# A change to a kernel

A Trainium2 kernel in raw Bass. Each change is traced through the code before it is run; then its result is given, and at the end why.

## The inputs

From the reference program:

~~~python
kernel_name = 'mk_gnn_preln_d4_gnn_r64_a08bd0'
~~~

The reference program's inputs, by name, type and shape:

~~~text
x: float32 [50000, 128]
src: int32 [12500]
dst: int32 [12500]
L0_gnn_W: float32 [128, 128]
L0_gnn_source_scorer: float32 [8, 1, 16]
L0_gnn_target_scorer: float32 [8, 1, 16]
L1_gnn_ctx: float32 [1, 64]
L1_gnn_W1: float32 [128, 128]
L1_gnn_b1: float32 [128]
L1_gnn_W2: float32 [128, 128]
L1_gnn_b2: float32 [128]
L1_gnn_Wg: float32 [64, 128]
L1_gnn_bg: float32 [128]
L1_gnn_Wb: float32 [64, 128]
L2_gnn_W_msg1: float32 [256, 128]
L2_gnn_b_msg1: float32 [128]
L2_gnn_W_msg2: float32 [128, 128]
L2_gnn_b_msg2: float32 [128]
L2_gnn_W_upd1: float32 [256, 128]
L2_gnn_b_upd1: float32 [128]
L2_gnn_W_upd2: float32 [128, 128]
L2_gnn_b_upd2: float32 [128]
L3_gnn_W1: float32 [128, 256]
L3_gnn_b1: float32 [256]
L3_gnn_W2: float32 [256, 128]
L3_gnn_b2: float32 [128]
~~~

## The kernel

This version passes the check below. Parts that the changes do not touch are left out, as marked.

~~~python
import concourse.bass as bass
from concourse import mybir
from contextlib import ExitStack, contextmanager
from collections import namedtuple
def gnn_four_layers(nc, T, out):
    f32, i32, bf16 = mybir.dt.float32, mybir.dt.int32, mybir.dt.bfloat16
    ALU = mybir.AluOpType
    ACT = mybir.ActivationFunctionType
    AX = mybir.AxisListType
    x_in, src_in, dst_in = T["x"], T["src"], T["dst"]
    N, D = x_in.shape
    E = src_in.shape[0]
    H, F = T["L0_gnn_source_scorer"].shape[0], T["L0_gnn_source_scorer"].shape[2]
    P = 125
    TG = 4
    GR = P * TG
    NT, NG = E // P, E // GR
    ND = N // GR
    J = N // H
    NJ = J // P
    GPN = D // F
    GW = D + 2 * H
    FW = H + D
    MW = D + H + 1
# ... lines 25 to 31 left out
    slot_of = dram("slot_of", (N, 1), i32)
# ... lines 33 to 46 left out
    def rows(t):
        return t.rearrange("(n p t) d -> n p t d", p=P, t=TG)
    CUTS = ((0, 112), (112, P))
    DONE = 16 * len(CUTS)
    def move(eng, tile, view, sem, store=False):
        for a, z in CUTS:
            if store:
                eng.dma_start(view[a:z], tile[a:z]).then_inc(sem, 16)
            else:
                eng.dma_start(tile[a:z], view[a:z]).then_inc(sem, 16)
    def gather(gp, dst, table, index, limit, sem):
        gp.indirect_dma_start(dst, None, table, bass.IndirectOffsetOnAxis(index, 0), bounds_check=limit,
                              oob_is_err=False).then_inc(sem, 16)
    top = ExitStack()
    with top:
        def sb(name, shape, dt=f32, ctx=top):
            return ctx.enter_context(nc.sbuf_tensor(name, shape, dt))
# ... lines 64 to 76 left out
        w_feat = sb("w_feat", [128, H, GW])
        w1 = sb("w1", [128, D])
        w2g = sb("w2g", [128, D])
        wm1 = sb("wm1", [128, 2, D])
        wm2 = sb("wm2", [128, D])
        wu1 = sb("wu1", [128, 2, D])
        wu2 = sb("wu2", [128, D])
        w31 = sb("w31", [128, 2 * D])
        w32 = sb("w32", [128, 2, D])
        b1_col = sb("b1_col", [128, 1])
        bm1_col = sb("bm1_col", [128, 1])
        bu1_col = sb("bu1_col", [128, 1])
        b31_col = sb("b31_col", [128, 2])
# ... lines 90 to 92 left out
        BIAS_OUT1, BIAS_M2, BIAS_U2, BIAS_32 = range(4)
# ... lines 94 to 96 left out
        idx = sb("idx", [128, 6, NT], i32)
        SRC, DST, LAST, SLOT, SRC_SLOT, DST_SLOT = range(6)
# ... lines 99 to 105 left out
        psum = top.enter_context(nc.psum_tensor("psum", [128, 8, 512], f32))
# ... lines 107 to 147 left out
                def load(dst, src):
                    n_w[0] += 16
                    sp.dma_start(dst, src).then_inc(s_w, 16)
# ... lines 151 to 212 left out
                def step(ins):
                    steps[0] += 1
                    ins.then_inc(s_v, 1)
                    v.wait_ge(s_v, steps[0])
# ... lines 217 to 271 left out
        C = 20
        def counters(ctx, prefix, names):
            names = (names + " hold").split()
            return namedtuple("Counters", names)(*[sem(f"{prefix}_{n}", ctx) for n in names])
        def dma_counters(ctx, name, n):
            return [sem(f"{name}{b}", ctx) for b in range(n)]
        def start(eng, s, *dma):
            for one in s:
                eng.sem_inc(one, C)
            for many in dma:
                for one in many:
                    eng.sem_inc(one, DONE)
        def before(k):
            return DONE * k + DONE
        def landed(k):
            return DONE * k + 2 * DONE
        def count_one(gp, dst, table, sem):
            gather(gp, dst, table, nowhere[0:P, :], table.shape[0] - 1, sem)
        SL = 5
        SI = NG // SL
        assert NG % SL == 0 and ND % SL == 0
        def in_order(eng, turn, groups=NG):
            with eng.Fori(0, groups // SL) as i:
                for b in range(SL):
                    turn(i, b, SL * i + b)
        def staggered(eng, step, most, groups=NG):
            def run(i, t, turn=None):
                def late(k):
                    c, b = divmod(t - k, SL)
                    if turn is None or 0 <= SL * (turn + c) + b < groups:
                        yield i + c, b, SL * (i + c) + b
# ... lines 303 to 314 left out
        def reused(n):
            return n - SL + 1 + C
# ... lines 317 to 327 left out
        def ln_power(gp, ln, s, k):
            gp.wait_ge(s.var, k + 1 + C)
            gp.sem_inc(s.order, 1)
            gp.tensor_tensor(ln.rstd[0:P, :], ln.var[0:P, :], neghalf[0:P, :], ALU.pow).then_inc(s.rstd, 1)
        def ln_apply(v, x, ln, scale, xn, done):
            for t in range(TG):
                last = v.tensor_scalar(xn[0:P, t, :], x[0:P, t, :], ln.mv[0:P, t, 0:1], scale[0:P, t:t + 1],
                                       ALU.subtract, ALU.mult)
            last.then_inc(done, 1)
        TV = TG // 2
        def ln_apply_first(v, x, ln, xn, done, shifted):
            v.scalar_tensor_tensor(ln.shift[0:P, TV:TG], ln.mv[0:P, TV:TG, 0], -1.0, ln.rstd[0:P, TV:TG],
                                   ALU.mult, ALU.mult).then_inc(shifted, 1)
            for t in range(TV):
                last = v.tensor_scalar(xn[0:P, t, :], x[0:P, t, :], ln.mv[0:P, t, 0:1], ln.rstd[0:P, t:t + 1],
                                       ALU.subtract, ALU.mult)
            last.then_inc(done, 1)
        def ln_apply_rest(act, x, ln, xn, done):
            for t in range(TV, TG):
                last = act.activation(xn[0:P, t, :], x[0:P, t, :], ACT.Identity, bias=ln.shift[0:P, t:t + 1],
                                      scale=ln.rstd[0:P, t:t + 1])
            last.then_inc(done, 1)
        def ln_buffers(ctx, name, n):
            st = sb(f"{name}_st", [128, n, TG, 6], ctx=ctx)
            mv = sb(f"{name}_mv", [128, n, TG, 2], ctx=ctx)
            var = sb(f"{name}_var", [128, n, TG], ctx=ctx)
            rstd = sb(f"{name}_rstd", [128, n, TG], ctx=ctx)
            shift = sb(f"{name}_shift", [128, n, TG], ctx=ctx)
            Norm = namedtuple("Norm", "st mv var rstd shift")
            return [Norm(st[:, b], mv[:, b], var[:, b], rstd[:, b], shift[:, b]) for b in range(n)]
        def transposes(pe, ps, x):
            for t in range(TG):
                last = pe.transpose(ps[:, t * P:(t + 1) * P], x[0:P, t, :], ident[0:P, 0:P])
            return last
        def rows_times(pe, ps, cols, w, start=True, stop=True):
            for t in range(TG):
                last = pe.matmul(ps[0:P, t * D:(t + 1) * D], cols[:, t * P:(t + 1) * P], w, start=start,
                                 stop=start or (stop and t == TG - 1))
            return last
        def bias_rows(pe, ps, which):
            pe.matmul(ps[0:P, :], ones3[:, 0:P], bias_parts[:, which, :], start=True, stop=False)
        def flat(x):
# ... lines 370 to 379 stand in the diff
            hT = sb("f_hT", [128, L, GR], ctx=ctx)
# ... lines 381 to 387 stand in the diff
            d_tgt = dma_counters(ctx, "f_targets_stored", 2)
            d_map, d_xs, d_xst = sem("f_map_written", ctx), sem("f_xsrc_gathered", ctx), sem("f_xsrc_stored", ctx)
            xv = x_in.rearrange("(h j) d -> j h d", h=H)
# ... lines 391 to 453 stand in the diff
                            act.activation(
                                tab[0:P, j, :, 4 * q:4 * q + 4].rearrange("p g h -> p h g"),
                                ps[:, :, D + H:GW], ACT.Copy).then_inc(s.feat, 1)
                            act.activation(
                                tgt[0:P, j, :, 4 * q:4 * q + 4].rearrange("p g h -> p h g"),
                                ps[:, :, D:D + H], ACT.Copy).then_inc(s.score, 1)
                            if q == 1:
                                act.wait_ge(s.feat, 2 * n + 2 + C)
# ... lines 462 to 488 stand in the diff
                K = 3
                LAYERS = 2 if taps else 3
                KU = 2 if taps else 4
                R = 5
                NI = groups // L
                TASKS, PRODUCTS = K * L, LAYERS * L
                assert groups % L == 0 and PRODUCTS % R == 0 and PRODUCTS % 2 == 0 and L >= 5
                res = sb(prefix + "_res", [128, L, TG, D], ctx=ctx)
                ln = ln_buffers(ctx, prefix, L)
                xn = sb(prefix + "_xn", [128, L, TG, D], ctx=ctx)
                hT = sb(prefix + "_hT", [128, 2, GR], ctx=ctx)
                uT = sb(prefix + "_uT", [128, R, 2, GR], ctx=ctx)
                hid = sb(prefix + "_hid", [128, L, TG, D], ctx=ctx) if taps else None
                if map_reads:
                    cur = sb(prefix + "_cur", [128, L, 2, TG], i32, ctx=ctx)
# ... lines 504 to 506 left out
                d_x = dma_counters(ctx, prefix + "_x_loaded", L)
                d_out = dma_counters(ctx, prefix + "_out_stored", L)
# ... lines 509 to 601 left out
                def _(pe):
# ... lines 603 to 605 left out
                    with pe.Fori(0, NI) as i:
                        for t in range(PRODUCTS + 2):
# ... lines 608 to 619 left out
                            if t >= 2:
# ... lines 621 to 631 left out
                                if taps and k == 0:
                                    pe.wait_ge(s.hid, L * i + r - 1 + C)
                                    for c in range(TG):
                                        last = pe.transpose(bank(6 + r % 2)[0:P, c * D:(c + 1) * D],
# ... lines 636 to 638 left out
                def _(act):
                    FUNC = ((ACT.Identity, b1_col), (ACT.Silu, bu1_col), (ACT.Relu, b31_col))
                    with act.Fori(0, NI) as i:
                        for t in range(-1, TASKS + 4):
                            if 0 <= t - 1 < PRODUCTS:
                                c = t - 1
                                f, bias = FUNC[c // L]
                                for half in range(halves(c)):
                                    act.wait_ge(s.u, col_of(i, c, half) + 1 + C)
                                    act.activation(uT[:, c % R, half, :], col_bank(c, half)[:, 0:GR],
                                                   f, bias=bias[:, half:half + 1]).then_inc(s.uT, 1)
                            if 0 <= t < PRODUCTS:
                                act.wait_ge(s.tr, row_of(i, t) + 1 + C)
                                act.activation(hT[:, t % 2, :], bank(t % 2)[:, 0:GR], ACT.Relu).then_inc(s.hT, 1)
                            if t + 1 < TASKS:
                                q = t + 1
                                act.wait_ge(s.shift, norm_of(i, q) + 1 + C)
                                if taps:
                                    act.wait_ge(d_xn[q % L], before(K * i + q // L))
                                ln_apply_rest(act, res[:, q % L], ln[q % L], xn[:, q % L], s.xa)
                            if taps and 0 <= t - 3 < L:
                                b = t - 3
                                act.wait_ge(s.htr, L * i + b + 1 + C)
                                act.wait_ge(d_hid[b], before(i))
                                act.activation(flat(hid[0:P, b]), bank(6 + b % 2)[0:P], ACT.Copy).then_inc(s.hid, 1)
                            if dst is not None and 0 <= t - 4 - 2 * L < L:
                                b = t - 4 - 2 * L
                                act.wait_ge(s.res, row_of(i, 2 * L + b) + 1 + C)
# ... lines 667 to 786 stand in the diff
                in_order(sp, lambda i, b, n: chain.load(sp, i, b, n), groups)
                chain.stored(sp)
            @blk.vector
            def _(v):
                chain.begin(v)
                def step(late):
                    chain.norms(v, late)
                    chain.residuals(v, late)
                    chain.leaky(v, late)
                staggered(v, step, CHAIN, groups)
            @blk.gpsimd
            def _(gp):
                staggered(gp, lambda late: chain.powers(gp, late), CHAIN, groups)
# ... lines 800 to 804 left out
                def step(late):
                    chain.evacuations(act, late)
                    chain.norms_rest(act, late)
# ... lines 808 to 814 left out
        def run_sums(pe, ps, m, sel):
            for t in range(TG):
                last = pe.matmul(ps[:, t * P:(t + 1) * P], m[0:P, t, :], sel[0:P, t * P:(t + 1) * P],
                                 start=True, stop=True)
            return last
        def run_carry(v, ps, sums, s, b, n, tiles=range(TG)):
            for t in tiles:
                before_it = sums[:, b, t * P - 1:t * P] if t else sums[:, (b - 1) % SL, GR - 1:GR]
                v.wait_ge(s.sum, TG * n + t + 1 + C)
                v.scalar_tensor_tensor(sums[:, b, t * P:(t + 1) * P],
                                       same_bc[:, bass.ds(GR * n + t * P, P)], before_it,
                                       ps[:, t * P:(t + 1) * P], ALU.mult, ALU.add).then_inc(s.sum, 1)
        def stage_indices(gp, cur, which, s, n, k=1):
            gp.tensor_copy(cur, idx[0:P, which, tiles(n)]).then_inc(s.cur, 1)
            gp.wait_ge(s.cur, k * (n + 1) + C)
            gp.sem_inc(s.order, 1)
        with phase() as ctx:
            fs = sb("a_fs", [128, SL, TG, FW], ctx=ctx)
            fd = sb("a_fd", [128, SL, TG, H], ctx=ctx)
            xd = sb("a_xd", [128, SL, TG, D], ctx=ctx)
            cur = sb("a_cur", [128, SL, 2, TG], i32, ctx=ctx)
# ... lines 836 to 847 left out
            ln = ln_buffers(ctx, "a", SL)
            s = counters(ctx, "a", "cur order z zn ez el w msg ones sel selc tot1 totc rw agg x1 deg dv dvs dvl st mv var rstd sc g1n g1")
            d_fs = dma_counters(ctx, "a_fs", SL)
            d_fd = dma_counters(ctx, "a_fd", SL)
            d_xd = dma_counters(ctx, "a_xd", SL)
# ... lines 853 to 859 stand in the diff
                def step(late):
# ... lines 861 to 882 stand in the diff
                start(v, s)
                for one in (*d_x1, *d_g1):
                    v.sem_inc(one, DONE)
                v.memset(msg[:, :, :, D + H:MW], 1.0).then_inc(s.ones, 1)
                v.memset(tot[:, :, :, :], 0.0).then_inc(s.ones, 1)
                v.wait_ge(s.ones, 2 + C)
                chain.begin(v)
                def step(late):
# ... lines 891 to 897 stand in the diff
                        v.wait_ge(s.dvl, n + 1 + C)
                        v.tensor_copy(dinv_last[0:P, tiles(n)], deg[0:P, b]).then_inc(s.dvs, 1)
                        v.wait_ge(s.rstd, n + 1 + C)
                        v.tensor_tensor(sc[0:P, b], ln[b].rstd[0:P], deg[0:P, b], ALU.mult).then_inc(s.sc, 1)
                        v.wait_ge(s.sc, n + 1 + C)
                        ln_apply(v, xd[:, b], ln[b], sc[:, b], agg[:, b], s.g1n)
                    for i, b, n in late(0):
# ... lines 905 to 909 left out
                        v.tensor_tensor(z[0:P, b], fs[0:P, b, :, 0:H], fd[0:P, b], ALU.add).then_inc(s.z, 1)
                        v.wait_ge(s.z, n + 1 + C)
                        v.tensor_scalar(zn[0:P, b], z[0:P, b], 0.0, None, ALU.min).then_inc(s.zn, 1)
                    for i, b, n in late(1):
                        v.wait_ge(s.totc, TG * (n + 1) + C)
                        v.reciprocal(rw[0:P, b], tot[0:P, b, :, D:D + H]).then_inc(s.rw, 1)
                        v.tensor_scalar(deg[0:P, b], tot[0:P, b, :, D + H], 1.0, 1.0, ALU.add, ALU.max).then_inc(s.deg, 1)
                        v.wait_ge(s.rw, n + 1 + C)
                        v.wait_ge(d_g1[b], before(i))
                        v.tensor_tensor(agg[0:P, b].rearrange("p t (h f) -> p t h f", f=F),
                                        tot[0:P, b, :, 0:D].rearrange("p t (h f) -> p t h f", f=F),
                                        rw[0:P, b].unsqueeze(3).broadcast_to((P, TG, H, F)), ALU.mult).then_inc(s.agg, 1)
                    for i, b, n in late(0):
                        v.wait_ge(s.ez, n + 1 + C)
                        v.tensor_scalar(ez[0:P, b], ez[0:P, b], 1.0, 0.2, ALU.subtract, ALU.mult).then_inc(s.el, 1)
                        v.wait_ge(s.el, 2 * n + 1 + C)
# ... lines 926 to 932 stand in the diff
                        v.tensor_tensor(msg[0:P, b, :, 0:D].rearrange("p t (h f) -> p t h f", f=F),
                                        fs[0:P, b, :, H:FW].rearrange("p t (h f) -> p t h f", f=F),
                                        msg[0:P, b, :, D:D + H].unsqueeze(3).broadcast_to((P, TG, H, F)), ALU.mult).then_inc(s.msg, 1)
                    for i, b, n in late(1):
                        v.wait_ge(s.x1, n + 1 + C)
                        ln_stats(v, xd[:, b], ln[b], s, n)
                staggered(v, step, CHAIN)
            @blk.scalar
            def _(act):
                def step(late):
                    chain.evacuations(act, late)
# ... lines 944 to 950 stand in the diff
                        act.wait_ge(s.el, 2 * n + 2 + C)
                        act.activation(msg[0:P, b, :, D:D + H], z[0:P, b], ACT.Exp).then_inc(s.w, 1)
                        for t in range(TG):
                            act.wait_ge(s.tot1, TG * n + t + 1 + C)
                            act.activation(tot[0:P, b, t, :], bank(t % 2)[0:P, 0:MW], ACT.Copy).then_inc(s.totc, 1)
                    chain.norms_rest(act, late)
                staggered(act, step, CHAIN)
            @blk.tensor
            def _(pe):
                def step(late):
                    chain.products(pe, late)
                    for i, b, n in late(0):
# ... lines 963 to 965 left out
                        for t in range(TG):
                            ps = bank(t % 2)[0:P, 0:MW]
                            pe.wait_ge(s.totc, TG * n + t - 1 + C)
                            pe.matmul(ps, sel[0:P, t * P:(t + 1) * P], msg[0:P, b, t, :], start=True, stop=False)
                            pe.wait_ge(s.totc, TG * n + t + C)
                            prev = tot[0:P, b, t - 1, :] if t else tot[0:P, (b - 1) % SL, TG - 1, :]
                            pe.matmul(ps, selc[0:P, t * P:(t + 1) * P], prev, start=False, stop=True).then_inc(s.tot1, 1)
                staggered(pe, step, CHAIN)
            @blk.sync
            def _(sp):
# ... lines 976 to 986 stand in the diff
                    sp.wait_ge(d_g1[b], before(SI))
        def convolution(prefix, first, nb_view, self_view, over_tab, x_view, out_views):
            with phase() as ctx:
                hs = sb(prefix + "_hs", [128, SL, TG, D], ctx=ctx)
                gd = sb(prefix + "_gd", [128, SL, TG, D], ctx=ctx)
                xd = None if first else sb(prefix + "_xd", [128, SL, TG, D], ctx=ctx)
# ... lines 993 to 995 left out
                cur = sb(prefix + "_cur", [128, SL, TG], i32, ctx=ctx)
# ... lines 997 to 999 left out
                ln = ln_buffers(ctx, prefix, SL)
                s = counters(ctx, prefix, "cur order sel m ps sum rows u dl leaky o st mv var rstd x")
                d_hs = dma_counters(ctx, prefix + "_hs", SL)
                d_gd = dma_counters(ctx, prefix + "_gd", SL)
                d_xd = dma_counters(ctx, prefix + "_xd", SL)
# ... lines 1005 to 1007 left out
                PS_OUT = SL
                blk = ctx.enter_context(nc.Block())
                @blk.sync
                def _(sp):
                    def turn(i, b, n):
                        sp.wait_ge(s.m, reused(n))
                        move(sp, hs[:, b], nb_view[n], d_hs[b])
                        move(sp, gd[:, b], self_view[n], d_gd[b])
                        if not first:
                            sp.wait_ge(s.u, TG * (n - SL + 1) + C)
                            move(sp, xd[:, b], x_view[n], d_xd[b])
# ... lines 1019 to 1140 left out
                    def step(late):
                        for i, b, n in late(0):
                            sp.wait_ge(s.trs, reused(n))
                            move(sp, hs[:, b], hsv[n], d_hs[b])
                        for i, b, n in late(2):
                            sp.wait_ge(d_x3[b], before(i))
                            move(sp, xd[:, b], xdv[n], d_xd[b])
# ... lines 1148 to 1254 left out
        def isomorphism_layer():
            with phase() as ctx:
# ... lines 1257 to 1272 left out
                PS_SUM, PS_H, PS_OUT = 0, 2, 4
# ... lines 1274 to 1276 left out
                    def turn(i, b, n):
                        sp.wait_ge(s.m, reused(n))
                        move(sp, hs[:, b], hsv[n], d_hs[b])
                        move(sp, gd[:, b], gdv[n], d_gd[b])
                        sp.wait_ge(d_out[b], 16 * TG * i + 16)
                        move(sp, xd[:, b], xdv[n], d_xd[b])
# ... lines 1283 to 1354 left out
                    def turn(i, b, n):
                        for half in range(2):
                            act.wait_ge(s.rows, reused(n))
                            act.wait_ge(s.u, 2 * n + half + 1 + C)
                            act.activation(hT[:, b, half, :], bank(PS_H + half)[:, 0:GR], ACT.Relu,
                                           bias=b31_col[:, half:half + 1]).then_inc(s.h, 1)
# ... lines 1361 to 1385 left out
~~~

## The check

Each version is built for the chip and then run in the instruction-level simulator with its race detector on. The run must end, and the outputs must be finite and agree with the reference within bounds. A version can fail by a data race, a semaphore race, a deadlock, NaN or inf, wrong values, a read of memory that it has not written, or a refusal by the build. The simulator fills memory that was never written with NaN and refuses most reads of bytes that still belong to an earlier tile.

## Change 1, to the kernel above

~~~diff
--- before.py
+++ after.py
@@ -370,10 +370,123 @@
             return x.rearrange("p t d -> p (t d)")
         def bank(b):
             return psum[:, b, :]
+        LAYERS = range(3)
+        CHAIN = 2 * len(LAYERS)
+        def node_chain(ctx, prefix, first, groups, banks):
+            xin = sb(prefix + "_xin", [128, SL, TG, D], ctx=ctx)
+            res = sb(prefix + "_res", [128, SL, TG, D], ctx=ctx)
+            xn = sb(prefix + "_xn", [128, len(LAYERS), TG, D], ctx=ctx)
+            hT = sb(prefix + "_hT", [128, len(LAYERS), GR], ctx=ctx)
+            uT = sb(prefix + "_uT", [128, 4, GR], ctx=ctx)
+            ln = [ln_buffers(ctx, f"{prefix}{k}", SL) for k in LAYERS]
+            s = [counters(ctx, f"{prefix}{k}", "st mv var rstd order shift xn xa tr hT u uT leaky rows res") for k in LAYERS]
+            d_x = dma_counters(ctx, prefix + "_x_loaded", SL)
+            d_out = dma_counters(ctx, prefix + "_out_stored", SL)
+            src, dst = rows(x_in), rows(out)
+            W_COL = ((w1[:, :],), (wu1[:, 0, :],), (w31[:, 0:D], w31[:, D:2 * D]))
+            W_ROW = ((w2g[:, :],), (wu2[:, :],), (w32[:, 0, :], w32[:, 1, :]))
+            BIAS = (BIAS_OUT1, BIAS_U2, BIAS_32)
+            FUNC = ((ACT.Identity, b1_col), (ACT.Silu, bu1_col), (ACT.Relu, b31_col))
+            TR, COL, ROW = banks
+            def rows_in(k, b):
+                return xin[:, b] if k == 0 else res[:, b]
+            def load(sp, i, b, n):
+                sp.wait_ge(s[0].res, reused(n))
+                move(sp, xin[:, b], src[n + first], d_x[b])
+            def stored(sp):
+                for b in range(SL):
+                    sp.wait_ge(d_out[b], before(groups // SL))
+            def begin(v):
+                for k in LAYERS:
+                    start(v, s[k])
+                for one in (*d_x, *d_out):
+                    v.sem_inc(one, DONE)
+            def norms(v, late):
+                for k in LAYERS:
+                    for i, b, n in late(2 * k + 1):
+                        v.wait_ge(s[k].rstd, n + 1 + C)
+                        v.wait_ge(s[k].tr, n + C)
+                        ln_apply_first(v, rows_in(k, b), ln[k][b], xn[:, k], s[k].xn, s[k].shift)
+                for i, b, n in late(0):
+                    v.wait_ge(d_x[b], landed(i))
+                    ln_stats(v, xin[:, b], ln[0][b], s[0], n)
+            def residuals(v, late):
+                for k in LAYERS:
+                    for i, b, n in late(2 * k + 2):
+                        v.wait_ge(s[k].rows, n + 1 + C)
+                        if k == 0:
+                            v.wait_ge(d_out[b], before(i))
+                        v.tensor_tensor(flat(res[0:P, b]), flat(rows_in(k, b)[0:P]), bank(ROW[k])[0:P],
+                                        ALU.add).then_inc(s[k].res, 1)
+                        if k + 1 < len(LAYERS):
+                            v.wait_ge(s[k].res, n + 1 + C)
+                            ln_stats(v, res[:, b], ln[k + 1][b], s[k + 1], n)
+            def leaky(v, late):
+                for i, b, n in late(1):
+                    v.wait_ge(s[0].uT, n + 1 + C)
+                    v.scalar_tensor_tensor(uT[:, 0, :], uT[:, 0, :], 0.2, uT[:, 0, :], ALU.mult, ALU.max).then_inc(s[0].leaky, 1)
+            def powers(gp, late, lag=0):
+                for k in LAYERS:
+                    for i, b, n in late(2 * k + lag):
+                        ln_power(gp, ln[k][b], s[k], n)
+            def free(pe, late, uses, banks, me, counter):
+                for u, (k, half, per_group) in enumerate(uses):
+                    if banks[u] == banks[me]:
+                        for i, b, n in late(2 * k + (1 if u < me else 2)):
+                            pe.wait_ge(counter[k], per_group * n + half + 1 + C)
+            TR_USES = [(k, 0, 1) for k in LAYERS]
+            COL_USES = [(k, half, len(W_COL[k])) for k in LAYERS for half in range(len(W_COL[k]))]
+            def products(pe, late):
+                for k in LAYERS:
+                    for i, b, n in late(2 * k + 1):
+                        pe.wait_ge(s[k].xn, n + 1 + C)
+                        pe.wait_ge(s[k].xa, n + 1 + C)
+                        free(pe, late, TR_USES, TR, k, [one.hT for one in s])
+                        transposes(pe, bank(TR[k]), xn[:, k]).then_inc(s[k].tr, 1)
+                for u, (k, half, per_group) in enumerate(COL_USES):
+                    for i, b, n in late(2 * k + 1):
+                        pe.wait_ge(s[k].hT, n + 1 + C)
+                        free(pe, late, COL_USES, COL, u, [one.uT for one in s])
+                        pe.matmul(bank(COL[u])[:, 0:GR], W_COL[k][half], hT[:, k, :], start=True, stop=True).then_inc(s[k].u, 1)
+                for k in LAYERS:
+                    for i, b, n in late(2 * k + 1):
+                        pe.wait_ge(s[k].uT, len(W_COL[k]) * (n + 1) + C)
+                        if k == 0:
+                            pe.wait_ge(s[0].leaky, n + 1 + C)
+                        pe.wait_ge(s[k].res, n + C)
+                        bias_rows(pe, bank(ROW[k]), BIAS[k])
+                        for half, w in enumerate(W_ROW[k]):
+                            last = rows_times(pe, bank(ROW[k]), uT[:, k + half], w, start=False,
+                                              stop=half == len(W_ROW[k]) - 1)
+                        last.then_inc(s[k].rows, 1)
+            def evacuations(act, late):
+                for k in LAYERS:
+                    for i, b, n in late(2 * k + 1):
+                        act.wait_ge(s[k].tr, n + 1 + C)
+                        act.activation(hT[:, k, :], bank(TR[k])[:, 0:GR], ACT.Relu).then_inc(s[k].hT, 1)
+                for u, (k, half, per_group) in enumerate(COL_USES):
+                    for i, b, n in late(2 * k + 1):
+                        f, bias = FUNC[k]
+                        act.wait_ge(s[k].u, per_group * n + half + 1 + C)
+                        act.activation(uT[:, k + half, :], bank(COL[u])[:, 0:GR], f, bias=bias[:, half:half + 1]).then_inc(s[k].uT, 1)
+                for i, b, n in late(CHAIN):
+                    act.wait_ge(s[2].res, n + 1 + C)
+                    move(act, res[:, b], dst[n + first], d_out[b], store=True)
+            def norms_rest(act, late):
+                for k in LAYERS:
+                    for i, b, n in late(2 * k):
+                        act.wait_ge(s[k].shift, n + 1 + C)
+                        ln_apply_rest(act, rows_in(k, b), ln[k][b], xn[:, k], s[k].xa)
+            Chain = namedtuple("Chain", "load stored begin norms residuals leaky powers products evacuations norms_rest")
+            return Chain(load, stored, begin, norms, residuals, leaky, powers, products, evacuations, norms_rest)
+        WITH_FEATURES, WITH_ATTENTION, ALONE = 0, NG, 2 * NG
         with phase() as ctx:
             L = 4
-            NI = NJ // 2
-            assert NI == NG
+            UNITS = NJ * 2
+            assert UNITS // L == NG
+            def late_units(late, u, k):
+                for i, b, n in late(0 if u >= k else 1):
+                    yield n, (u - k) % L, L * n + (u - k) % L
             xr = sb("f_x", [128, L, TG, D], ctx=ctx)
             ln = ln_buffers(ctx, "f", L)
             xn = sb("f_xn", [128, L, TG, D], ctx=ctx)
@@ -381,7 +494,8 @@
             tab = sb("f_tab", [128, 2, GPN, FW], ctx=ctx)
             tgt = sb("f_tgt", [128, 2, GPN, H], ctx=ctx)
             xs = sb("f_xs", [128, TG, D], ctx=ctx)
-            cur = sb("f_cur", [128, 4, TG], i32, ctx=ctx)
+            cur_src = sb("f_cur_src", [128, TG], i32, ctx=ctx)
+            cur_map = sb("f_cur_map", [128, 2, TG], i32, ctx=ctx)
             s = counters(ctx, "f", "st mv var rstd order xn tr hT mm feat score cur")
             d_x = dma_counters(ctx, "f_x_loaded", L)
             d_tab = dma_counters(ctx, "f_table_stored", 2)
@@ -391,63 +505,78 @@
             tabv = feat_tab.rearrange("(j g) c -> j g c", g=GPN)
             tgtv = tgt_tab.rearrange("(j g) h -> j g h", g=GPN)
             xsv = slots(xsrc_d)
+            chain = node_chain(ctx, "o", WITH_FEATURES, NG, banks=((3, 3, 3), (4, 4, 4, 4), (5, 6, 7)))
+            PS_TR, PS_F = 0, 1
             blk = ctx.enter_context(nc.Block())
             @blk.sync
             def _(sp):
-                with sp.Fori(0, NI) as i:
+                def turn(i, lane, n):
+                    chain.load(sp, i, lane, n)
                     for b in range(L):
                         j, q = b // 2, b % 2
-                        sp.wait_ge(s.xn, L * i + b + 1 - L + C)
-                        move(sp, xr[:, b], xv[bass.ds((2 * i + j) * P, P), 4 * q:4 * q + 4, :], d_x[b])
-                    sp.wait_ge(d_xs, 16 * TG * (i + 1))
-                    move(sp, xs, xsv[i], d_xst, store=True)
+                        sp.wait_ge(s.xn, L * n + b + 1 - L + C)
+                        move(sp, xr[:, b], xv[bass.ds((2 * n + j) * P, P), 4 * q:4 * q + 4, :], d_x[b])
+                    sp.wait_ge(d_xs, 16 * TG * (n + 1))
+                    move(sp, xs, xsv[n], d_xst, store=True)
+                in_order(sp, turn)
+                chain.stored(sp)
                 for b in range(2):
-                    sp.wait_ge(d_tab[b], before(NI))
-                    sp.wait_ge(d_tgt[b], before(NI))
-                sp.wait_ge(d_xst, before(NI))
+                    sp.wait_ge(d_tab[b], before(NG))
+                    sp.wait_ge(d_tgt[b], before(NG))
+                sp.wait_ge(d_xst, before(NG))
             @blk.vector
             def _(v):
                 start(v, s, d_x, d_tab, d_tgt, [d_xst])
-                with v.Fori(0, NI) as i:
-                    for b in range(L):
-                        v.wait_ge(d_x[b], landed(i))
-                        ln_stats(v, xr[:, b], ln[b], s, L * i + b)
-                    for b in range(L):
-                        v.wait_ge(s.rstd, L * i + b + 1 + C)
-                        v.wait_ge(s.tr, L * i + b + 1 - L + C)
-                        ln_apply(v, xr[:, b], ln[b], ln[b].rstd, xn[:, b], s.xn)
+                chain.begin(v)
+                def step(late):
+                    for u in range(L):
+                        for i, b, n in late_units(late, u, 2):
+                            v.wait_ge(s.rstd, n + 1 + C)
+                            v.wait_ge(s.tr, n + 1 - L + C)
+                            ln_apply(v, xr[:, b], ln[b], ln[b].rstd, xn[:, b], s.xn)
+                        for i, b, n in late_units(late, u, 0):
+                            v.wait_ge(d_x[b], landed(i))
+                            ln_stats(v, xr[:, b], ln[b], s, n)
+                        if u < 3:
+                            (chain.norms, chain.residuals, chain.leaky)[u](v, late)
+                staggered(v, step, CHAIN)
             @blk.tensor
             def _(pe):
-                with pe.Fori(0, NI) as i:
-                    for b in range(L + 1):
-                        if b < L:
-                            pe.wait_ge(s.xn, L * i + b + 1 + C)
-                            pe.wait_ge(s.hT, L * i + b - 1 + C)
-                            transposes(pe, bank(b % 2), xn[:, b]).then_inc(s.tr, 1)
-                        if b >= 1:
-                            n, q = L * i + b - 1, (b - 1) % 2
+                def step(late):
+                    for u in range(L):
+                        for i, b, n in late_units(late, u, 0):
+                            pe.wait_ge(s.xn, n + 1 + C)
+                            pe.wait_ge(s.hT, n + C)
+                            transposes(pe, bank(PS_TR), xn[:, b]).then_inc(s.tr, 1)
+                        if u == 1:
+                            chain.products(pe, late)
+                        for i, b, n in late_units(late, u, 1):
+                            q = b % 2
                             pe.wait_ge(s.hT, n + 1 + C)
-                            pe.wait_ge(s.score, n - 1 + C)
+                            pe.wait_ge(s.score, n + C)
                             for h in range(4):
-                                last = pe.matmul(psum[0:P, 2 + 2 * q + h // 2, h % 2 * 256:h % 2 * 256 + GW],
-                                                 hT[:, b - 1, h * P:(h + 1) * P], w_feat[:, 4 * q + h, :],
+                                last = pe.matmul(psum[0:P, PS_F + h // 2, h % 2 * 256:h % 2 * 256 + GW],
+                                                 hT[:, b, h * P:(h + 1) * P], w_feat[:, 4 * q + h, :],
                                                  start=True, stop=True)
                             last.then_inc(s.mm, 1)
+                staggered(pe, step, CHAIN)
             @blk.scalar
             def _(act):
-                with act.Fori(0, NI) as i:
-                    for b in range(L + 1):
-                        if b < L:
-                            act.wait_ge(s.tr, L * i + b + 1 + C)
-                            act.wait_ge(s.mm, L * i + b + 1 - L + C)
-                            act.activation(hT[:, b, :], bank(b % 2)[:, 0:GR], ACT.Relu).then_inc(s.hT, 1)
-                        if b >= 1:
-                            n, j, q = L * i + b - 1, (b - 1) // 2, (b - 1) % 2
+                def step(late):
+                    for u in range(L):
+                        for i, b, n in late_units(late, u, 0):
+                            act.wait_ge(s.tr, n + 1 + C)
+                            act.wait_ge(s.mm, n + 1 - L + C)
+                            act.activation(hT[:, b, :], bank(PS_TR)[:, 0:GR], ACT.Relu).then_inc(s.hT, 1)
+                        if u == 1:
+                            chain.evacuations(act, late)
+                        for i, b, n in late_units(late, u, 1):
+                            j, q = b // 2, b % 2
                             if q == 0:
                                 act.wait_ge(d_tab[j], before(i))
                                 act.wait_ge(d_tgt[j], before(i))
                             act.wait_ge(s.mm, n + 1 + C)
-                            ps = psum[0:P, 2 + 2 * q:4 + 2 * q, :].rearrange("p a (h c) -> p (a h) c", h=2)
+                            ps = psum[0:P, PS_F:PS_F + 2, :].rearrange("p a (h c) -> p (a h) c", h=2)
                             act.activation(
                                 tab[0:P, j, :, H:FW].rearrange("p g (h f) -> p h g f", f=F)[:, 4 * q:4 * q + 4],
                                 ps[:, :, 0:D].rearrange("p h (g f) -> p h g f", f=F), ACT.Copy).then_inc(s.feat, 1)
@@ -462,27 +591,38 @@
                                 act.wait_ge(s.score, n + 1 + C)
                                 move(act, tab[:, j], tabv[bass.ds((2 * i + j) * P, P), :, :], d_tab[j], store=True)
                                 move(act, tgt[:, j], tgtv[bass.ds((2 * i + j) * P, P), :, :], d_tgt[j], store=True)
+                    chain.norms_rest(act, late)
+                staggered(act, step, CHAIN)
             @blk.gpsimd
             def _(gp):
+                def step(late):
+                    for u in range(L):
+                        for i, b, n in late_units(late, u, 0):
+                            if b == 0:
+                                gp.wait_ge(d_xst, before(i))
+                                gp.sem_inc(s.order, 1)
+                                gp.tensor_copy(cur_src[0:P, :], idx[0:P, SRC, bass.ds(TG * i, TG)]).then_inc(s.cur, 1)
+                                gp.wait_ge(s.cur, 2 * i + 1 + C)
+                                gp.sem_inc(s.order, 1)
+                            if b == 2:
+                                gp.wait_ge(d_map, 16 * TG * i + 16)
+                                gp.sem_inc(s.order, 1)
+                                gp.tensor_copy(cur_map[0:P, :, :], idx[0:P, LAST:SLOT + 1, bass.ds(TG * i, TG)]).then_inc(s.cur, 1)
+                                gp.wait_ge(s.cur, 2 * i + 2 + C)
+                                gp.sem_inc(s.order, 1)
+                            for t in range(2 * b % TG, 2 * b % TG + 2):
+                                if b < 2:
+                                    gather(gp, xs[0:P, t, :], x_in, cur_src[0:P, t:t + 1], N - 1, d_xs)
+                                else:
+                                    gp.indirect_dma_start(slot_of, bass.IndirectOffsetOnAxis(cur_map[0:P, 0, t:t + 1], 0),
+                                                          cur_map[0:P, 1, t:t + 1], None, bounds_check=N - 1,
+                                                          oob_is_err=False).then_inc(d_map, 16)
+                        for i, b, n in late_units(late, u, 1):
+                            ln_power(gp, ln[b], s, n)
+                    chain.powers(gp, late)
                 count_one(gp, xs[0:P, 0, :], x_in, d_map)
-                with gp.Fori(0, NI) as i:
-                    gp.wait_ge(d_xst, before(i))
-                    gp.sem_inc(s.order, 1)
-                    gp.wait_ge(d_map, 16 * TG * i + 16)
-                    gp.sem_inc(s.order, 1)
-                    gp.tensor_copy(cur[0:P, :, :], idx[0:P, 0:4, bass.ds(TG * i, TG)]).then_inc(s.cur, 1)
-                    gp.wait_ge(s.cur, i + 1 + C)
-                    gp.sem_inc(s.order, 1)
-                    for t in range(TG):
-                        gather(gp, xs[0:P, t, :], x_in, cur[0:P, SRC, t:t + 1], N - 1, d_xs)
-                        if t % 2 == 1:
-                            ln_power(gp, ln[t // 2], s, L * i + t // 2)
-                    for t in range(TG):
-                        gp.indirect_dma_start(slot_of, bass.IndirectOffsetOnAxis(cur[0:P, LAST, t:t + 1], 0),
-                                              cur[0:P, SLOT, t:t + 1], None, bounds_check=N - 1,
-                                              oob_is_err=False).then_inc(d_map, 16)
-                        if t % 2 == 1:
-                            ln_power(gp, ln[2 + t // 2], s, L * i + 2 + t // 2)
+                gp.wait_ge(d_map, 16)
+                staggered(gp, step, CHAIN)
                 gp.wait_ge(d_map, 16 * TG * NG + 16)
         def row_chain(prefix, src, groups, L, dst=None, taps=None, map_reads=False):
             with phase() as ctx:
@@ -667,120 +807,9 @@
                                 move(act, res[:, b], dst[L * i + b], d_out[b], store=True)
         row_chain("e", slots(xsrc_d), NG, 5, taps=[slots(xn0_src), slots(xn2_src), slots(xn3_src), slots(hid_src)],
                   map_reads=True)
-        LAYERS = range(3)
-        CHAIN = 2 * len(LAYERS)
-        def node_chain(ctx, prefix, first, groups, banks):
-            xin = sb(prefix + "_xin", [128, SL, TG, D], ctx=ctx)
-            res = sb(prefix + "_res", [128, SL, TG, D], ctx=ctx)
-            xn = sb(prefix + "_xn", [128, len(LAYERS), TG, D], ctx=ctx)
-            hT = sb(prefix + "_hT", [128, len(LAYERS), GR], ctx=ctx)
-            uT = sb(prefix + "_uT", [128, 4, GR], ctx=ctx)
-            ln = [ln_buffers(ctx, f"{prefix}{k}", SL) for k in LAYERS]
-            s = [counters(ctx, f"{prefix}{k}", "st mv var rstd order shift xn xa tr hT u uT leaky rows res") for k in LAYERS]
-            d_x = dma_counters(ctx, prefix + "_x_loaded", SL)
-            d_out = dma_counters(ctx, prefix + "_out_stored", SL)
-            src, dst = rows(x_in), rows(out)
-            W_COL = ((w1[:, :],), (wu1[:, 0, :],), (w31[:, 0:D], w31[:, D:2 * D]))
-            W_ROW = ((w2g[:, :],), (wu2[:, :],), (w32[:, 0, :], w32[:, 1, :]))
-            BIAS = (BIAS_OUT1, BIAS_U2, BIAS_32)
-            FUNC = ((ACT.Identity, b1_col), (ACT.Silu, bu1_col), (ACT.Relu, b31_col))
-            TR, COL, ROW = banks
-            def rows_in(k, b):
-                return xin[:, b] if k == 0 else res[:, b]
-            def load(sp, i, b, n):
-                sp.wait_ge(s[0].res, reused(n))
-                move(sp, xin[:, b], src[n + first], d_x[b])
-            def stored(sp):
-                for b in range(SL):
-                    sp.wait_ge(d_out[b], before(groups // SL))
-            def begin(v):
-                for k in LAYERS:
-                    start(v, s[k])
-                for one in (*d_x, *d_out):
-                    v.sem_inc(one, DONE)
-            def norms(v, late):
-                for k in LAYERS:
-                    for i, b, n in late(2 * k + 1):
-                        v.wait_ge(s[k].rstd, n + 1 + C)
-                        v.wait_ge(s[k].tr, n + C)
-                        ln_apply_first(v, rows_in(k, b), ln[k][b], xn[:, k], s[k].xn, s[k].shift)
-                for i, b, n in late(0):
-                    v.wait_ge(d_x[b], landed(i))
-                    ln_stats(v, xin[:, b], ln[0][b], s[0], n)
-            def residuals(v, late):
-                for k in LAYERS:
-                    for i, b, n in late(2 * k + 2):
-                        v.wait_ge(s[k].rows, n + 1 + C)
-                        if k == 0:
-                            v.wait_ge(d_out[b], before(i))
-                        v.tensor_tensor(flat(res[0:P, b]), flat(rows_in(k, b)[0:P]), bank(ROW[k])[0:P],
-                                        ALU.add).then_inc(s[k].res, 1)
-                        if k + 1 < len(LAYERS):
-                            v.wait_ge(s[k].res, n + 1 + C)
-                            ln_stats(v, res[:, b], ln[k + 1][b], s[k + 1], n)
-            def leaky(v, late):
-                for i, b, n in late(1):
-                    v.wait_ge(s[0].uT, n + 1 + C)
-                    v.scalar_tensor_tensor(uT[:, 0, :], uT[:, 0, :], 0.2, uT[:, 0, :], ALU.mult, ALU.max).then_inc(s[0].leaky, 1)
-            def powers(gp, late, lag=0):
-                for k in LAYERS:
-                    for i, b, n in late(2 * k + lag):
-                        ln_power(gp, ln[k][b], s[k], n)
-            def free(pe, late, uses, banks, me, counter):
-                for u, (k, half, per_group) in enumerate(uses):
-                    if banks[u] == banks[me]:
-                        for i, b, n in late(2 * k + (1 if u < me else 2)):
-                            pe.wait_ge(counter[k], per_group * n + half + 1 + C)
-            TR_USES = [(k, 0, 1) for k in LAYERS]
-            COL_USES = [(k, half, len(W_COL[k])) for k in LAYERS for half in range(len(W_COL[k]))]
-            def products(pe, late):
-                for k in LAYERS:
-                    for i, b, n in late(2 * k + 1):
-                        pe.wait_ge(s[k].xn, n + 1 + C)
-                        pe.wait_ge(s[k].xa, n + 1 + C)
-                        free(pe, late, TR_USES, TR, k, [one.hT for one in s])
-                        transposes(pe, bank(TR[k]), xn[:, k]).then_inc(s[k].tr, 1)
-                for u, (k, half, per_group) in enumerate(COL_USES):
-                    for i, b, n in late(2 * k + 1):
-                        pe.wait_ge(s[k].hT, n + 1 + C)
-                        free(pe, late, COL_USES, COL, u, [one.uT for one in s])
-                        pe.matmul(bank(COL[u])[:, 0:GR], W_COL[k][half], hT[:, k, :], start=True, stop=True).then_inc(s[k].u, 1)
-                for k in LAYERS:
-                    for i, b, n in late(2 * k + 1):
-                        pe.wait_ge(s[k].uT, len(W_COL[k]) * (n + 1) + C)
-                        if k == 0:
-                            pe.wait_ge(s[0].leaky, n + 1 + C)
-                        pe.wait_ge(s[k].res, n + C)
-                        bias_rows(pe, bank(ROW[k]), BIAS[k])
-                        for half, w in enumerate(W_ROW[k]):
-                            last = rows_times(pe, bank(ROW[k]), uT[:, k + half], w, start=False,
-                                              stop=half == len(W_ROW[k]) - 1)
-                        last.then_inc(s[k].rows, 1)
-            def evacuations(act, late):
-                for k in LAYERS:
-                    for i, b, n in late(2 * k + 1):
-                        act.wait_ge(s[k].tr, n + 1 + C)
-                        act.activation(hT[:, k, :], bank(TR[k])[:, 0:GR], ACT.Relu).then_inc(s[k].hT, 1)
-                for u, (k, half, per_group) in enumerate(COL_USES):
-                    for i, b, n in late(2 * k + 1):
-                        f, bias = FUNC[k]
-                        act.wait_ge(s[k].u, per_group * n + half + 1 + C)
-                        act.activation(uT[:, k + half, :], bank(COL[u])[:, 0:GR], f, bias=bias[:, half:half + 1]).then_inc(s[k].uT, 1)
-                for i, b, n in late(CHAIN):
-                    act.wait_ge(s[2].res, n + 1 + C)
-                    move(act, res[:, b], dst[n + first], d_out[b], store=True)
-            def norms_rest(act, late):
-                for k in LAYERS:
-                    for i, b, n in late(2 * k):
-                        act.wait_ge(s[k].shift, n + 1 + C)
-                        ln_apply_rest(act, rows_in(k, b), ln[k][b], xn[:, k], s[k].xa)
-            Chain = namedtuple("Chain", "load stored begin norms residuals leaky powers products evacuations norms_rest")
-            return Chain(load, stored, begin, norms, residuals, leaky, powers, products, evacuations, norms_rest)
-        GROUPS_A = (0, NG)
-        GROUPS_ALONE = (NG, ND)
         with phase() as ctx:
-            groups = GROUPS_ALONE[1] - GROUPS_ALONE[0]
-            chain = node_chain(ctx, "n", GROUPS_ALONE[0], groups, banks=((0, 1, 0), (2, 3, 2, 3), (4, 5, 6)))
+            groups = ND - ALONE
+            chain = node_chain(ctx, "n", ALONE, groups, banks=((0, 1, 0), (2, 3, 2, 3), (4, 5, 6)))
             blk = ctx.enter_context(nc.Block())
             @blk.sync
             def _(sp):
@@ -853,7 +882,7 @@
             d_x1 = dma_counters(ctx, "a_x1_stored", SL)
             d_g1 = dma_counters(ctx, "a_g1_stored", SL)
             x1v, t1v = slots(x1_dst), slots(tab1)
-            chain = node_chain(ctx, "o", GROUPS_A[0], NG, banks=((2, 3, 2), (4, 4, 4, 4), (5, 6, 7)))
+            chain = node_chain(ctx, "q", WITH_ATTENTION, NG, banks=((2, 2, 2), (3, 4, 3, 4), (5, 6, 7)))
             blk = ctx.enter_context(nc.Block())
             @blk.gpsimd
             def _(gp):
@@ -861,22 +890,26 @@
                     for i, b, n in late(0):
                         gp.wait_ge(s.msg, reused(n))
                         gp.sem_inc(s.order, 1)
-                        gp.wait_ge(d_x1[b], before(i))
+                        gp.wait_ge(d_xd[b], 16 * TG * i + 16)
                         gp.sem_inc(s.order, 1)
                         stage_indices(gp, cur[0:P, b], slice(SRC, DST + 1), s, n)
                         for t in range(TG):
                             gather(gp, fs[0:P, b, t, :], feat_tab, cur[0:P, b, 0, t:t + 1], N - 1, d_fs[b])
-                    chain.powers(gp, late, lag=1)
-                    for i, b, n in late(0):
                         for t in range(TG):
                             gather(gp, fd[0:P, b, t, :], tgt_tab, cur[0:P, b, 1, t:t + 1], N - 1, d_fd[b])
+                        gp.wait_ge(d_x1[b], before(i))
+                        gp.sem_inc(s.order, 1)
                         for t in range(TG):
                             gather(gp, xd[0:P, b, t, :], x_in, cur[0:P, b, 1, t:t + 1], N - 1, d_xd[b])
-                    for i, b, n in late(2):
+                    chain.powers(gp, late)
+                    for i, b, n in late(3):
                         gp.wait_ge(s.deg, n + 1 + C)
                         gp.sem_inc(s.order, 1)
                         gp.tensor_tensor(dv[0:P, b], deg[0:P, b], neghalf[0:P, :], ALU.pow).then_inc(s.dv, 1)
                         ln_power(gp, ln[b], s, n)
+                for b in range(SL):
+                    count_one(gp, xd[0:P, b, 0, :], x_in, d_xd[b])
+                    gp.wait_ge(d_xd[b], 16)
                 staggered(gp, step, CHAIN)
             @blk.vector
             def _(v):
@@ -891,7 +924,7 @@
                     chain.norms(v, late)
                     chain.residuals(v, late)
                     chain.leaky(v, late)
-                    for i, b, n in late(3):
+                    for i, b, n in late(4):
                         v.wait_ge(s.dv, n + 1 + C)
                         v.tensor_copy(dinv[0:P, tiles(n)], dv[0:P, b]).then_inc(s.dvs, 1)
                         v.tensor_tensor(deg[0:P, b], dv[0:P, b], islast[0:P, tiles(n)], ALU.mult).then_inc(s.dvl, 1)
@@ -926,7 +959,7 @@
                         v.scalar_tensor_tensor(z[0:P, b], z[0:P, b], 0.0, ez[0:P, b], ALU.max, ALU.add).then_inc(s.el, 1)
                     for i, b, n in late(1):
                         v.wait_ge(s.agg, n + 1 + C)
-                        v.wait_ge(d_xd[b], 16 * TG * (i + 1))
+                        v.wait_ge(d_xd[b], 16 * TG * (i + 1) + 16)
                         v.tensor_tensor(flat(xd[0:P, b]), flat(xd[0:P, b]), flat(agg[0:P, b]), ALU.add).then_inc(s.x1, 1)
                     for i, b, n in late(0):
                         v.wait_ge(s.w, n + 1 + C)
@@ -944,7 +977,7 @@
                     for i, b, n in late(0):
                         act.wait_ge(s.zn, n + 1 + C)
                         act.activation(ez[0:P, b], zn[0:P, b], ACT.Exp).then_inc(s.ez, 1)
-                    for i, b, n in late(3):
+                    for i, b, n in late(4):
                         act.wait_ge(s.g1n, n + 1 + C)
                         act.activation(flat(agg[0:P, b]), flat(agg[0:P, b]), ACT.Relu).then_inc(s.g1, 1)
                     for i, b, n in late(0):
@@ -976,11 +1009,11 @@
                 def step(late):
                     for i, b, n in late(0):
                         chain.load(sp, i, b, n)
-                    for i, b, n in late(3):
+                    for i, b, n in late(4):
                         sp.wait_ge(s.g1, n + 1 + C)
                         move(sp, xd[:, b], x1v[n], d_x1[b], store=True)
                         move(sp, agg[:, b], t1v[n], d_g1[b], store=True)
-                staggered(sp, step, 3)
+                staggered(sp, step, 4)
                 chain.stored(sp)
                 for b in range(SL):
                     sp.wait_ge(d_x1[b], before(SI))
~~~

### Trace

1. The hunks in order.
 - `node_chain`, `LAYERS` and `CHAIN` (6) move above the feature phase, text unchanged; `WITH_FEATURES, WITH_ATTENTION, ALONE` = 0, NG, 2*NG appear; `late_units` appears; `NI = NJ // 2` becomes `UNITS`.
 - Feature buffers: `f_cur` becomes `f_cur_src` and `f_cur_map`; a chain "o" is added with banks 3, 4, 5 to 7; feature banks become PS_TR 0 and PS_F 1, 2.
 - All five feature engines change from a `Fori` over NI to `in_order` or `staggered`; chain calls are inserted among the four units.
 - The copy of `node_chain` after `row_chain` goes away; "n" starts at ALONE.
 - Attention: chain "q" on banks 2; 3, 4; 5 to 7. `powers` loses its lag, late(2) becomes late(3), late(3) becomes late(4), `d_xd` gets a primer of 16, and the wait on `d_x1` moves down to the xd gathers.

2. Indices of `late_units`. `staggered` gives `late(k)` group T-k at step T (`divmod(t - k, SL)`, yield `SL * (i + c) + b`). With k=0, unit u of group T; with k=1, units u-1, where u=0 gives unit 3 of group T-1; with k=2, u=0 and 1 give units 2 and 3 of group T-1, u=2 and 3 give units 0 and 1 of group T. Each unit comes up once, in rising order 4n+b. The first yielded value is the group, so `landed(i)` and `before(i)` count groups. These agree with `start`, which adds DONE to d_x, d_tab, d_tgt and d_xst.

3. PSUM in the feature phase. Transposes use bank 0, products banks 1 and 2, chain banks 3 to 7. Bank 0 is rewritten after `s.hT` reaches n + C, so after unit n-1 was read. Banks 1 and 2 are rewritten after `s.score` reaches n + C; score follows feat on the same Activation queue, strict FIFO, and its read of `ps` comes last. No bank is shared between the chain and the features.

4. Staging on gpsimd. Before rewriting `cur_src` for group n it waits for `d_xst` at before(n), which follows all TG gathers of group n-1. `cur_map` waits for `d_map` at 16*TG*n + 16; the primer gives the first 16. `s.cur` gets two increments per group, waits 2n+1 and 2n+2. These close. `xs[0]` is written by the primer and by the first gather; `gp.wait_ge(d_map, 16)` stands between.

5. Order on the vector engine at step T, in the feature phase. For each u: `ln_apply` of unit u-2, then `ln_stats` of unit u, then `(chain.norms, chain.residuals, chain.leaky)[u](v, late)`. Written out:
 - u=0: apply (T-1, 2); stats (T, 0); norms.
 - u=1: apply (T-1, 3); stats (T, 1); residuals.
 - u=2: apply (T, 0); stats (T, 2); leaky.
 - u=3: apply (T, 1); stats (T, 3).
 Each apply increments `s.xn` once. When leaky is reached, `s.xn` has had 4T + 1 increments, value 4T + 1 + C.

6. Order on the tensor engine at step T:
 - u=0: transposes (T, 0), waiting `s.xn` at 4T + 1 + C; product of (T-1, 3).
 - u=1: transposes (T, 1), waiting `s.xn` at 4T + 2 + C; then `if u == 1: chain.products(pe, late)`; then the product of (T, 0).
 The chain's products therefore stand behind the transpose of unit 1.

7. Question: can leaky at step T be served while the vector engine stands at u=2? `leaky` takes late(1), group T-1, and waits `v.wait_ge(s[0].uT, n + 1 + C)`, i.e. T + C. That count comes from `evacuations`, late(2*0 + 1) = late(1), the same group T-1 in the same step T. It waits `act.wait_ge(s[k].u, per_group * n + half + 1 + C)`, incremented by the layer 0 matmul in `products`, late(1), again at step T. No earlier step issues that matmul for group T-1.

8. First step with leaky work, T=1 (at T=0, late(1) has no group, and the vector engine passes u=2 freely). Does everything up to u=2 arrive? Norms of group 0 need rstd, from `chain.powers` at the end of gpsimd step 0, and tr at 0 + C; both are met. Apply (0, 2) needs a power taken at gpsimd step 0, u=3. Apply (0, 3) needs one from step 1, u=0, behind `d_xst` at before(1), which the store of group 0's xs satisfies. Apply (1, 0) needs the power taken at u=1 and `s.tr` at 4 + 1 - 4 + C = 1 + C, both met. `s.xn` is now 5 + C.
 Vector then waits for `s[0].uT` at 1 + C. It holds C: the only begin increment is `start(v, s[k])`.
 Tensor: transposes (1, 0) need 5 + C and pass. Product (0, 3) passes. Transposes (1, 1) need `s.xn` at 6 + C.
 The sixth increment is apply (1, 1) on vector at u=3, after leaky.

9. Could another path break it? Activation at step 1, u=1 itself waits `s.tr` for unit (1, 1) before `chain.evacuations`, so it is stuck one place behind the tensor engine. `s[0].uT` is incremented only by `evacuations`, and `s.xn` only by `ln_apply` of the feature units. Each engine's own wait blocks its following instructions. The Trainium skill states strict FIFO for Vector and Activation queues and program order for matmuls; its one pull-ahead is of weight loads, which raise no counter here. The cycle is closed: vector leaky → Activation uT → tensor `u` → tensor transposes (1, 1) → vector apply (1, 1), behind leaky. The left-out lines 303 to 314 drive `step`; they cannot change the order inside one step.

10. Remaining places. The attention hunk: `d_xd` gets 16 from the primer, and the vector engine asks 16*TG*(i+1) + 16, consistent; gpsimd waits for each primer before the real gathers. Late(4) for x1 stores follows late(3) powers. The COL banks 3, 4, 3, 4 are guarded by `free`, where uses sharing a bank wait on each other's uT. `node_chain` is defined before its first call. Chain "q" covers groups NG to 2*NG, "n" from 2*NG, so output rows are covered once.

11. Weighing. The cycle at step 1 of the feature phase depends on no timing: 6 + C is demanded while 5 + C is the most vector can give before leaky. Nothing found earlier races or refuses, and later phases are not reached. The forecast is a hang, whether reported by the build, the simulator or a timeout.

Verdict before the run: it deadlocks (chance of passing: 4 in 100).

### Result

The version deadlocked.

~~~text
DeadlockException: Deadlock detected!
simulate(): machine quiescent with 6 timeline(s) still parked — deadlock:
  Core 0: DVE waits for ACT, ACT waits for PE, PE waits for DVE.
  The program has branches, so an instruction said to be still to come may never run.
  Core 0: DVE is stuck at I-972 (TensorScalarPtr, kernel.py:427): o0_uT (Sem135) is 20 and must be >= 21. ACT I-5131 (Activation, kernel.py:471) would add 1, but comes 3 instructions after I-5126, where ACT is stuck; 14 more instructions would add to it.
  Core 0: ACT is stuck at I-5126 (EventSemaphore, just before kernel.py:570): f_tr (Sem106) is 25 and must be >= 26. PE I-3144 (Matmult, kernel.py:360) would add 1, but comes 4 instructions after I-3140, where PE is stuck; 54 more instructions would add to it.
  Core 0: PE is stuck at I-3140 (EventSemaphore, just before kernel.py:360): f_xn (Sem105) is 25 and must be >= 26. DVE I-978 (TensorScalarPtr, kernel.py:334) would add 1, but comes 5 instructions after I-972, where DVE is stuck; 54 more instructions would add to it.
  Core 0: PL is stuck at I-6739 (EventSemaphore, just before kernel.py:331): f_var (Sem102) is 27 and must be >= 28. DVE I-991 (TensorScalarPtr, kernel.py:327) would add 1, but comes 15 instructions after I-972, where DVE is stuck; 52 more instructions would add to it.
  Core 0: SP is stuck at I-24632 (FusedRegOps, just before kernel.py:56): f_xn (Sem105) is 25 and must be >= 26. DVE I-978 (TensorScalarPtr, kernel.py:334) would add 1, but comes 5 instructions after I-972, where DVE is stuck; 54 more instructions would add to it.
~~~

## Trying a fix

Step 8 found this cycle, and step 9 closed it. The message's `o0_uT` 20 against 21 is its C against 1 + C; `f_xn` 25 against 26 is its 5 + C against 6 + C; `f_tr` 25 against 26 is Activation's wait for unit (1, 1).

~~~diff
--- before.py
+++ after.py
@@ -538,6 +538,7 @@
                             v.wait_ge(d_x[b], landed(i))
                             ln_stats(v, xr[:, b], ln[b], s, n)
-                        if u < 3:
-                            (chain.norms, chain.residuals, chain.leaky)[u](v, late)
+                        if u < 2:
+                            (chain.norms, chain.residuals)[u](v, late)
+                    chain.leaky(v, late)
                 staggered(v, step, CHAIN)
             @blk.tensor
~~~

Leaky now follows apply (T, 1), so the tensor engine passes transposes (T, 1) and its products, and Activation raises `uT`. Residuals still need only the preceding step's rows, and `norms_rest` still needs the next step's norms, which stand ahead of leaky. No count or buffer changes. The remaining risk is a race or a slip in the attention hunk that the deadlock hid; the printed waits there agree, so passing is likely. Chance of passing: 83 in 100.

The patched version passed the check.

The run confirms that moving `chain.leaky` behind the unit loop cures the fault and that the rest of the change passes with it; the patched version was not run on a chip. It gives up leaky's place among the feature units. Standing behind the last `ln_stats` too is slightly more order than needed. "Residuals still need only the preceding step's rows" is false: layer 0 also has `v.wait_ge(d_out[b], before(i))`.

## Why change 1 failed

The code's rule: no wait may sit ahead, on its engine, of an instruction that the awaited increment depends on. Before the change the feature phase and the chain ran in separate phases, so no chain wait could stand ahead of a feature `ln_apply`.

A chip would hang too (not run): the Trainium skill's page on hangs lists unsatisfiable semaphore waits as a cause.

The trace in hindsight. The forecast was right, and steps 5 to 8 decided it. Step 1 is loose: "chain calls are inserted among the four units" does not hold for `chain.powers` and `chain.norms_rest`, which follow that loop, nor for `chain.load`, which precedes the loads; nothing rests on it. Step 9 touched the left-out body of `staggered`, but the printed order inside one `step` was enough. The failing run did not reach the attention phase of step 10; the patched version ran through it and passed.

To carry over. When two pipelines are interleaved in one step on several in-order engines, list each engine's order, over neighbouring steps too where a wait reaches across them, and check that no wait stands ahead, on its own engine, of an instruction that the awaited increment depends on, directly or through other engines.
